# A change to a kernel

A Trainium2 kernel in raw Bass. Each change is traced through the code before it is run; then its result is given, and at the end why.

## The inputs

From the reference program:

~~~python
kernel_name = 'mk_adaln_d1_jaxref_r8_7fcaa9'
~~~

The reference program's inputs, by name, type and shape:

~~~text
L0_attn_x: float32 [8, 256, 256]
L0_attn_W_qkv: float32 [8192, 256]
L0_attn_W_z: float32 [4096, 256]
L0_attn_W_b: float32 [32, 256]
L0_attn_W_a: float32 [32, 256]
L0_attn_conv_w: float32 [8192, 4]
L0_attn_dt_bias: float32 [32]
L0_attn_A_log: float32 [32]
L0_attn_norm_w: float32 [128]
L0_attn_W_out: float32 [256, 4096]
L0_ffn_w_gate: float32 [256, 1024]
L0_ffn_w_up: float32 [256, 1024]
L0_ffn_w_down: float32 [1024, 256]
L0_c: float32 [8, 256]
L0_wmod: float32 [256, 1536]
~~~

## The kernel

This version passes the check below. Parts that the changes do not touch are left out, as marked.

~~~python
from collections import namedtuple
from contextlib import ExitStack
import concourse.bass as bass
from concourse import mybir
ALU = mybir.AluOpType
ACT = mybir.ActivationFunctionType
AXX = mybir.AxisListType.X
F32 = mybir.dt.float32
F16 = mybir.dt.float16
P = 128
HP = P // 2
B, T, C = 8, 256, 256
NK, PV = 16, 2
NV = NK * PV
TAPS = 4
# ... lines 16 to 24 left out
STEPS = NK * NB
# ... lines 26 to 34 left out
W_SCALE = 64.0
Y_SCALE = P ** 0.5 / (2.0 * W_SCALE * W_SCALE)
BETA, EG, NEGP, BSUF, KINDS = 0, 1, 2, 3, 4
COLS_READY = 3
QCOLS, ZCOL, OCOL, WCOLS = 512, 1024, 1536, 2048
Step = namedtuple("Step", "hp i")
def adaln_deltanet_ffn(nc, x, wh, nw, wba, dtb, alog, wgate, wup, wdown, cT, wmod, out):
    with ExitStack() as ctx:
# ... lines 43 to 45 left out
        def sig(name):
            if name not in S:
                S[name] = ctx.enter_context(nc.semaphore(name))
            return S[name]
        def need(eng, name, count):
            if count <= 0:
                return
            eng.wait_ge(sig(name), count)
# ... lines 54 to 74 left out
        w_raw = sb("w_raw", [P, WCOLS + 4 * TAPS])
        w16 = sb("w16", [P, 2, 2, WCOLS], F16)
# ... lines 77 to 144 left out
        wg_raw = w_raw[:, 0:WCOLS]
# ... lines 146 to 148 left out
        wg_parts = [w16[:, 0, a].rearrange("p (k n) -> p k n", k=CK) for a in range(2)]
# ... lines 150 to 154 left out
        xn_f = w_raw[:, 0:WCOLS].rearrange("p (t c) -> p t c", c=C)
# ... lines 156 to 170 left out
        def N(s):
            return s.hp * LOOP + s.i
        def head(s):
            return s.hp * 2 + s.i // NB
        def blk(s):
            return s.i % NB
        def par(s):
            return (s.i // NB) % 2
        def ring(s):
            return s.i % 2
        def head_cols(s):
            return slice(head(s) * PV, head(s) * PV + PV)
        def col(kind, s, t, p_):
            h = head(s) * PV + p_
            return cols[:, kind, blk(s) * TL + t, h:h + 1]
# ... lines 186 to 189 left out
        def weights(s, part, lo, hi):
            return w16[:, par(s), part, lo:hi]
# ... lines 192 to 217 left out
        def _(sp):
# ... lines 219 to 228 left out
            sp.dma_start(w_raw[:], wh[0]).then_inc(sig("w_dma"), 16)
            sp.wait_ge(sig("gate_rows"), 5)
            sp.dma_start(gate_store, gate_rows.rearrange("p h c -> p (h c)")).then_inc(sig("gate_dma"), 16)
            def load_weights(head, count):
                need(sp, "w_lo", count * 4)
                need(sp, "wc", count)
                sp.dma_start(w_raw[:], wh[head]).then_inc(sig("w_dma"), 16)
            for head in range(1, NK):
                load_weights(head, head)
            sp.wait_ge(sig("w_lo"), NK * 4)
            sp.wait_ge(sig("wc"), NK)
            sp.dma_start(wg_raw, wgate.rearrange("p k n -> p (k n)")).then_inc(sig("w_dma"), 16)
# ... lines 241 to 276 left out
        def _(pool):
            gp = nc.gpsimd
            cst = sig("pool_const")
            gp.memset(ones[:], 1.0).then_inc(cst, 1)
            gp.memset(mhalf[:], -0.5).then_inc(cst, 1)
            gp.memset(eps[:], EPS_LN).then_inc(cst, 1)
            gp.memset(twoI[:], 2.0).then_inc(cst, 1)
            gp.memset(blockrows, 1.0).then_inc(cst, 1)
            pool.wait_ge(cst, 5)
            made = [5]
            def triangle(dst, src, op, fill, step, mult):
                made[0] += 1
                gp.affine_select(out=dst[:], in_=src[:], compare_op=op, fill=fill, base=0, pattern=[[step, P]],
                                 channel_multiplier=mult).then_inc(cst, 1)
            triangle(ident, ones, ALU.is_equal, 0.0, -1, 1)
            for i, size in enumerate(LEVELS):
                gp.affine_select(out=blockrows[:, i, :], in_=blockrows[:, i, :], compare_op=ALU.is_ge, fill=0.0,
                                 base=0, pattern=[[1, P]], channel_multiplier=-size).then_inc(sig("rows_lower"), 1)
            for i, size in enumerate(LEVELS):
                pool.wait_ge(sig("rows_lower"), i + 1)
                gp.affine_select(out=blockrows[:, i, :], in_=blockrows[:, i, :], compare_op=ALU.is_ge, fill=0.0,
# ... lines 298 to 306 left out
            def layernorm_rstd(b):
                ts = slice(b * TL, b * TL + TL)
                pool.wait_ge(sig("ln_aggr"), (b + 1) * TL)
                gp.tensor_tensor(ve[:, ts], mv[:, ts, 1], eps[:, 0:TL], ALU.add).then_inc(sig("ln_eps"), 1)
                pool.wait_ge(sig("ln_eps"), b + 1)
                gp.tensor_tensor(rstd[:, ts], ve[:, ts], mhalf[:, 0:TL], ALU.pow).then_inc(sig("ln_rstd"), 1)
            for b in range(NB):
                layernorm_rstd(b)
            gp.memset(e_b[:], 0.0).then_inc(sig("eb_clear"), 1)
            gp.tensor_copy(same[:, 0, :], ident16[:]).then_inc(sig("same_ends"), 1)
            gp.tensor_copy(same[:, 7, :], ones[:]).then_inc(sig("same_ends"), 1)
            pool.wait_ge(sig("mask_steps"), 7)
            for i in range(7):
                gp.affine_select(out=mask[:, i, :], in_=mask[:, i, :], compare_op=ALU.is_ge, fill=0.0, base=0,
                                 pattern=[[-1, P]], channel_multiplier=1).then_inc(sig("mask_steps"), 1)
            gp.affine_select(out=maskT1[:], in_=same[:, 1, :], compare_op=ALU.is_ge, fill=0.0, base=0,
                             pattern=[[1, P]], channel_multiplier=-1).then_inc(sig("mask_steps"), 1)
            pool.wait_ge(sig("eb_clear"), 1)
            def decay_operand(s):
# ... lines 326 to 329 left out
                ts = slice(blk(s) * TL, blk(s) * TL + TL)
                for part in range(2):
                    gp.tensor_tensor(by_tiles(g_le[:, part]), over_tiles(le16[:]),
                                     g_cols[:, part, ts, head_cols(s)].unsqueeze(3).broadcast_to([P, TL, PV, P]),
                                     ALU.mult).then_inc(sig("g_le"), 1)
            def queries_low(s):
# ... lines 336 to 339 left out
                gp.tensor_tensor(q16[:, 1].rearrange("p t s -> p (t s)"), cc[:, 1],
                                 q16[:, 0].rearrange("p t s -> p (t s)"), ALU.subtract).then_inc(sig("ql"), 1)
            def key_norm(s):
# ... lines 343 to 345 left out
                gp.tensor_tensor(rn[:], n2m[:, blk(s), 0], mhalf[:, 0:TL], ALU.pow).then_inc(sig("rn"), 1)
            def masked_beta(s):
                n = N(s)
                need(pool, "eb", n)
                if n == 0:
                    pool.wait_ge(sig("cols_ready"), COLS_READY)
                ts = slice(blk(s) * TL, blk(s) * TL + TL)
                gp.tensor_tensor(by_tiles(b_le[:]), over_tiles(le[:]),
                                 cols[:, BETA, ts, head_cols(s)].unsqueeze(3).broadcast_to([P, TL, PV, P]),
                                 ALU.mult).then_inc(sig("b_le"), 1)
            def decay_beta(s):
                n = N(s)
                need(pool, "ex", n * 2 + 2)
                need(pool, "pt", n)
                need(pool, "at", n)
                need(pool, "b_le", n + 1)
                gp.tensor_tensor(e_b[:, :, 1:P + 1], e_raw, b_le[:], ALU.mult).then_inc(sig("eb"), 1)
            def gate_output(s):
                n = N(s)
                need(pool, "zg", n * 2 + 2)
                need(pool, "oo", n + 1)
                need(pool, "o0", n + 1)
                need(pool, "oss", n + 1)
                gp.tensor_tensor(flat(osq[:]), o[:].rearrange("p t v d -> p (t v d)"), flat(zg[:]),
                                 ALU.mult).then_inc(sig("zo"), 1)
            def low_half(s):
                n = N(s)
                need(pool, "ah", n + 1)
                need(pool, "h_ps", (n - 1) * 2)
                gp.tensor_tensor(a_lo[:, ring(s)], at, a_hi[:], ALU.subtract).then_inc(sig("al"), 1)
            def output_scale(s):
                n = N(s)
                need(pool, "oss", n + 1)
                need(pool, "osc", n * 2)
                need(pool, "n2m", n + 1)
                gp.tensor_tensor(osc[:, 0], oss[:], n2m[:, blk(s), 1].unsqueeze(2).broadcast_to([P, TL, PV]),
                                 ALU.add).then_inc(sig("osc"), 1)
                need(pool, "osc", n * 2 + 1)
                need(pool, "go", n)
                gp.tensor_tensor(osc[:, 1].rearrange("p t v -> p (t v)"), osc[:, 0].rearrange("p t v -> p (t v)"),
                                 mhalf[:, 0:U], ALU.pow).then_inc(sig("osc"), 1)
            def scaled_output(s):
                n = N(s)
                need(pool, "osc", n * 2 + 2)
                need(pool, "zo", n + 1)
                need(pool, "gt_ps", n * 2)
                gp.tensor_tensor(go[:], osq[:],
                                 osc[:, 1].rearrange("p t v -> p (t v)").unsqueeze(2).broadcast_to([P, U, P]),
                                 ALU.mult).then_inc(sig("go"), 1)
            def first_inverse(s):
                n = N(s)
                need(pool, "a1", n + 1)
# ... lines 398 to 403 stand in the diff
                gp.tensor_tensor(y_acc[:, j], y_acc[:, j], x_f[j // TL % 2][:, j % TL], ALU.add).then_inc(sig("x2_ready"), 1)
            def hidden_rstd(j):
                pool.wait_ge(sig("ln_aggr"), NT + j + 1)
                need(pool, "xn", NT + j - 7 if j > 7 else 0)
                r_ = slice(j % 8, j % 8 + 1)
                gp.tensor_tensor(f_ve[:, r_], f_mv[:, j % 8, 1:2], eps[:, 0:1], ALU.add).then_inc(sig("ln_eps"), 1)
                pool.wait_ge(sig("ln_eps"), NB + j + 1)
                gp.tensor_tensor(f_rstd[:, r_], f_ve[:, r_], mhalf[:, 0:1], ALU.pow).then_inc(sig("ln_rstd"), 1)
            def hidden_low(j):
                b, ts = j // TL, slice(j % TL * P, j % TL * P + P)
                pool.wait_ge(sig("f_hi"), j + 1)
                gp.tensor_tensor(h16[:, 1, :, b, ts], h_f[:, j % 4], h16[:, 0, :, b, ts], ALU.subtract).then_inc(sig("f_lo"), 1)
            def add_residual(j):
                pool.wait_ge(sig("yo_mul"), j + 1)
                gp.tensor_tensor(yo[j % 2], yo[j % 2], y_acc[:, j], ALU.add).then_inc(sig("yo_ready"), 1)
            def body(s0, s1, s2, s3):
                if s3:
                    gate_output(s3)
                if s1:
                    queries_low(s1)
                    low_half(s1)
                if s3:
                    output_scale(s3)
# ... lines 427 to 432 stand in the diff
                    scaled_output(s3)
                if s0:
                    key_norm(s0)
                    decay_beta(s0)
            def last_bodies(s0, s1, s2, s3):
                gate_output(s3)
                if s2:
                    for j in range(TL):
                        add_input(j)
                if not s2:
                    hidden_low(2)
                    hidden_low(3)
                output_scale(s3)
                scaled_output(s3)
                if s2:
                    for j in range(TL):
                        hidden_rstd(j)
                    hidden_low(0)
                    hidden_low(1)
                if not s2:
                    add_input(TL)
                    hidden_rstd(TL)
            all_steps(pool, body, last_bodies)
            for u in range(UNITS):
                if u >= 3:
                    add_residual(u - 3)
                if 0 < u < NT - 3:
                    hidden_low(u + 3)
                if u + 5 < NT:
                    add_input(u + 5)
                    hidden_rstd(u + 5)
            for j in range(UNITS - 3, UNITS):
                add_residual(j)
        @block.tensor
        def _(pe):
            mm = nc.tensor.matmul
            def m(o_, l_, r_, start=True, stop=True):
                return mm(o_, l_, r_, start=start, stop=stop, skip_group_check=True)
            def tr(o_, i_, id_):
                return nc.tensor.transpose(o_, i_, id_)
            pe.wait_ge(sig("silu_c"), 3)
            pe.wait_ge(sig("cond_dma"), 48)
            for n_ in range(3):
                for kk in range(CK):
                    ins = m(bank[3 + n_][0:B, :], silu_c[:, kk, :], wmod_sb[kk][:, n_ * 512:n_ * 512 + 512],
                            start=(kk == 0), stop=(kk == CK - 1))
                ins.then_inc(sig("mod_ps"), 1)
            pe.wait_ge(sig("setup_dma"), 64)
            pe.wait_ge(sig("pool_const"), 6)
# ... lines 482 to 530 left out
            def project(i, s):
                if i == 0:
                    need(pe, "w_lo", (head(s) + 1) * 4)
                split_product(bP[i % 2][:],
                              [[weights(s, a, c * QCOLS + i * P, c * QCOLS + i * P + P) for a in range(2)] for c in range(CK)],
                              [[h16[:, a, c, blk(s), :] for a in range(2)] for c in range(CK)]).then_inc(sig("proj_ps"), 1)
            def decay_product(h, s):
                need(pe, "g_le", N(s) * 2 + 2)
                us_ = slice(4 * h, 4 * h + 4)
# ... lines 540 to 542 left out
            def z_rows(h, s):
                for t in range(2 * h, 2 * h + 2):
                    ins = split_product(bP[h][:, (t % 2) * C:(t % 2) * C + C],
                                        [[h16[:, a, k, blk(s), t * P:t * P + P] for a in range(2)] for k in range(CK)],
# ... lines 547 to 843 left out
            def expand(bk, parts, u):
                b, q, hh = u // TL, u // 2, u % 2
                ts = slice(q % BG * T, q % BG * T + T)
                for p_ in range(PLANES):
                    cols_ = slice(p_ * C + hh * P, p_ * C + hh * P + P)
# ... lines 849 to 853 left out
            def gate(u):
                pe.wait_ge(sig("f_lo"), (u // 2 + 1) * 2)
                pe.wait_ge(sig("w_lo"), NK * 4 + 4)
# ... lines 857 to 866 left out
            def up(u):
                if u == 0:
                    pe.wait_ge(sig("w_lo"), NK * 4 + 8)
# ... lines 870 to 937 left out
        def _(act):
            A = nc.scalar.activation
            act.wait_ge(sig("cond_dma"), 48)
            A(c_th, cT_sb, ACT.Tanh, scale=0.5).then_inc(sig("silu_c"), 1)
            for n_ in range(3):
                act.wait_ge(sig("mod_ps"), n_ + 1)
                A(mod_rows[:, n_ * 512:n_ * 512 + 512], bank[3 + n_][0:B, :], ACT.Copy).then_inc(sig("mod_copied"), 1)
            act.wait_ge(sig("rows_ps"), 1)
            A(expA, bank[2][:, NV:2 * NV], ACT.Exp).then_inc(sig("rows_ready"), 1)
            A(dtb_b, bank[2][:, 0:NV], ACT.Copy).then_inc(sig("rows_ready"), 1)
            act.wait_ge(sig("modT_ready"), 1)
            for b in range(NB):
                for k in range(CK):
                    act.wait_ge(sig("xnT_ps"), b * CK + k + 1)
                    for g in range(BG):
                        s_ = b * BG + g
                        A(hT[:, b, k, g * T:g * T + T], bank[k][:, g * T:g * T + T], ACT.Identity,
                          scale=modT[:, k * 6 + 1, s_:s_ + 1], bias=modT[:, k * 6, s_:s_ + 1]).then_inc(sig("hT"), 1)
                act.wait_ge(sig("hT"), (b + 1) * CK * BG)
                A(h16[:, 0, :, b, :], hT[:, b], ACT.Copy).then_inc(sig("h_high"), 1)
            act.wait_ge(sig("w_dma"), 16)
            for q in range(4):
                A(w16[:, 0, 0, q * 512:q * 512 + 512], w_raw[:, q * 512:q * 512 + 512], ACT.Copy,
                  scale=W_SCALE).then_inc(sig("w_hi"), 1)
            act.wait_ge(sig("ba_parts"), 2)
            A(ba_exp, ba_neg, ACT.Exp).then_inc(sig("ba_exp"), 1)
            A(ba_one, ba[:, :, 0:NV], ACT.Exp, scale=-1.0).then_inc(sig("ba_exp"), 1)
            act.wait_ge(sig("ba_exp"), 1)
            A(ba_neg, ba_exp, ACT.Ln, bias=1.0).then_inc(sig("ba_ln"), 1)
            act.wait_ge(sig("cum_ps"), 1)
            for i, bk in enumerate((bank[3], bank[6], bank[7])):
                ins = A(cols[:, EG + i], bk[:].rearrange("p (t h) -> p t h", h=NV), ACT.Exp)
            ins.then_inc(sig("cum_exp"), 1)
            def last_tap(i, s):
                n = N(s)
                need(act, "proj_ps", n * 4 + i + 1)
                if i == 0:
                    need(act, "kt_ps", n)
                    need(act, "wc", head(s) + 1)
                elif i == 1:
                    need(act, "kq_ps", n)
                    need(act, "qt_ps", n)
                    need(act, "ql", n)
                else:
                    need(act, "vt_ps", (n - 1) * 2 + i - 1)
                A(cc[:, i], bP[i % 2][:], ACT.Copy, scale=wc[:, par(s), i, 3:4]).then_inc(sig("tap"), 1)
            def split_weights(s):
                if head(s) + 1 >= NK:
                    return
                q, n = blk(s), N(s)
                need(act, "w_dma", (head(s) + 2) * 16)
                if q < 2:
                    need(act, "proj_ps", (n - q) * 4)
                elif q == 2:
# ... lines 992 to 999 stand in the diff
                need(act, "n2", n * 2)
                A(sq[:, i], grid(bB[i]), ACT.Square).then_inc(sig(f"sq{i}"), 1)
            def keys_normed(s):
                n = N(s)
                need(act, "kt_ps", n + 1)
                need(act, "rn", n + 1)
                need(act, "knt_ps", n - 1)
                if n == 0:
                    act.wait_ge(sig("gate_dma"), 16)
                for t in range(TL):
                    A(kn[:, ring(s), t], bB[0][:, t * P:t * P + P], ACT.Copy, scale=rn[:, t:t + 1]).then_inc(sig("kn"), 1)
            def keys_turned(s):
                n = N(s)
                need(act, "knt_ps", n + 1)
                need(act, "kx_ps", n)
                A(k16[:, 0], grid(bB[1]), ACT.Copy).then_inc(sig("kh"), 1)
            def queries_high(s):
                n = N(s)
                need(act, "conv1", n * 3 + 3)
                need(act, "kq_ps", n)
                need(act, "kx_ps", n)
                A(q16[:, 0].rearrange("p t s -> p (t s)"), cc[:, 1], ACT.Copy).then_inc(sig("qh"), 1)
            def cross_kept(s):
                n = N(s)
                need(act, "kx_ps", n + 1)
                need(act, "ks_ps", n - 1)
                need(act, "qs_ps", n - 1)
                A(kx[:, ring(s)].rearrange("p g i s -> p (g i) s"), grid(bB[1]), ACT.Copy).then_inc(sig("kx"), 1)
            def values_turned(p_, s):
                n = N(s)
                need(act, "vt_ps", n * 2 + p_ + 1)
                need(act, "rr", (n - 1) * 4)
                need(act, "u0_ps", n - 1)
                A(v[:, ring(s), :, p_], grid(bB[p_]), ACT.Copy).then_inc(sig("vv"), 1)
            def decay_exp(h, s):
                n = N(s)
                need(act, "e_ps", n * 2 + h + 1)
                need(act, "eb", n)
                A(e_raw[:, 4 * h:4 * h + 4], grid(bP[h]), ACT.Exp).then_inc(sig("ex"), 1)
            def high_half(s):
                n = N(s)
                need(act, "at", n + 1)
                need(act, "al", n)
                A(a_hi[:], at, ACT.Copy).then_inc(sig("ah"), 1)
            def inverse_odds(s):
                n = N(s)
                need(act, "h_ps", (n - 1) * 2)
                A(odds(inv[:, ring(s)]), ident16[:].rearrange("p (b h) -> p b h", h=2)[:, :, 1].unsqueeze(1)
                  .broadcast_to([P, U, HP]), ACT.Copy).then_inc(sig("io"), 1)
            def inverse_left(l, s):
                need(act, "left_ps", N(s) * NL + l + 1)
                A(lefts(inv[:, ring(s)], l), halves(bL[0], l), ACT.Copy).then_inc(sig("x_ready"), 1)
            def inverse_right(l, s):
                need(act, "right_ps", N(s) * NL + l + 1)
                A(rights(invT[:, ring(s)], l), halves(bL[1], l), ACT.Copy).then_inc(sig("xt_ready"), 1)
            def refined(s):
                n = N(s)
                need(act, "u1_ps", n)
                for h in range(2):
                    need(act, "tm_ps", n * 2 + h + 1)
                    A(tt[:, 4 * h:4 * h + 4], grid(bS[h]), ACT.Copy).then_inc(sig("tt"), 1)
            def first_scaled(s):
# ... lines 1062 to 1067 left out
                for g in range(BG):
                    for p_ in range(PV):
                        c_ = (g * PV + p_) * P
                        A(us[:, c_:c_ + P], bS[0][:, c_:c_ + P], ACT.Copy,
                          scale=col(BSUF, s, 2 * g, p_)).then_inc(sig("us"), 1)
            def first_kept(s):
# ... lines 1074 to 1076 left out
                A(u0, bS[0][:], ACT.Copy).then_inc(sig("u0"), 1)
            def first_output(s):
# ... lines 1079 to 1081 left out
                A(o[:].rearrange("p (g c) v d -> p g c (v d)", c=CH)[:, :, 0, :],
                  bS[0][:].rearrange("p (g n) -> p g n", g=BG), ACT.Copy).then_inc(sig("o0"), 1)
            def query_part(s):
# ... lines 1085 to 1087 left out
                for g in range(BG):
                    for p_ in range(PV):
                        c_ = (g * PV + p_) * P
                        A(qs[:, c_:c_ + P], bS[0][:, c_:c_ + P], ACT.Copy,
                          scale=col(EG, s, 2 * g + 1, p_)).then_inc(sig("qs"), 1)
            def second_kept(s):
# ... lines 1094 to 1096 left out
                A(u1, bS[1][:], ACT.Copy).then_inc(sig("u1"), 1)
            def output_squares(s):
# ... lines 1099 to 1103 left out
                A(osq[:], o[:].rearrange("p t v d -> p (t v) d"), ACT.Square).then_inc(sig("osq"), 1)
            def z_tanh(h, s):
# ... lines 1106 to 1108 left out
                A(zth[:, 2 * h:2 * h + 2].rearrange("p t d -> p (t d)"), bP[h][:], ACT.Tanh,
                  scale=0.5 / W_SCALE).then_inc(sig("z_tanh"), 1)
            def output_high(h, s):
# ... lines 1112 to 1114 left out
                A(goT16[:, 0, 4 * h:4 * h + 4], grid(bP[h]), ACT.Copy, scale=nw_sb[:, 0:1]).then_inc(sig("gh"), 1)
            def gate_weights_high():
                act.wait_ge(sig("w_dma"), (NK + 1) * 16)
                need(act, "y_ps", (STEPS - NB) * 2)
                need(act, "z_ps", (STEPS - NB) * 2)
                for q in range(4):
                    qs_ = slice(q * 512, q * 512 + 512)
                    A(w16[:, 0, 0, qs_], wg_raw[:, qs_], ACT.Copy, scale=W_SCALE).then_inc(sig("w_hi"), 1)
            def up_weights_high(lo, hi):
                act.wait_ge(sig("wu_dma"), 16)
                need(act, "e_ps", STEPS * 2)
                for q in range(lo, hi):
                    qs_ = slice(q * 512, q * 512 + 512)
                    A(wu_flat[0][:, qs_], wu_raw[:, qs_], ACT.Copy, scale=W_SCALE).then_inc(sig("w_hi"), 1)
            def hidden_turned(j):
                b, g, ts = j // TL, j // CH, slice(j % TL * P, j % TL * P + P)
# ... lines 1131 to 1136 left out
                for k in range(CK):
                    c_ = (j % 2) * C + k * P
                    A(h_f[:, j % 4, k], bk[:, c_:c_ + P], ACT.Identity, scale=modT[:, k * 6 + 4, g:g + 1],
                      bias=modT[:, k * 6 + 3, g:g + 1]).then_inc(sig("f_hT"), 1)
                act.wait_ge(sig("f_hT"), (j + 1) * CK)
                A(h16[:, 0, :, b, ts], h_f[:, j % 4], ACT.Copy).then_inc(sig("f_hi"), 1)
            def gate_silu(u):
                if u == 0:
                    act.wait_ge(sig("w_lo"), NK * 4 + 8)
                    act.wait_ge(sig("eb"), STEPS)
                need(act, "f_h", u * 2)
                for hf in range(2):
                    act.wait_ge(sig("gate_ps"), u * 2 + hf + 1)
                    A(f_gate[:, hf * 512:hf * 512 + 512], bank[2 + u % 2 * 2 + hf][:], ACT.Silu,
                      scale=1.0 / W_SCALE).then_inc(sig("f_silu"), 1)
            def magnitude(u):
                need(act, "f_adj", u * 3)
                act.wait_ge(sig("f_h"), u * 2 + 2)
                A(f_rank_in, f_h[u % 2], ACT.Abs).then_inc(sig("f_abs"), 1)
            def body(s0, s1, s2, s3):
# ... lines 1157 to 1160 left out
                if s0:
                    split_weights(s0)
# ... lines 1163 to 1259 left out
        def _(dve):
# ... lines 1261 to 1273 left out
            def layernorm(b):
                dve.wait_ge(sig("ln_rstd"), b + 1)
                need(dve, "xnT_ps", (b - 1) * CK)
                for t in range(TL):
                    n_ = b * TL + t
                    V.tensor_scalar(xn[b % 2][:, t, :], x_in[b][:, t, :], mv[:, n_, 0:1], rstd[:, n_:n_ + 1],
                                    ALU.subtract, ALU.mult).then_inc(sig("xn"), 1)
# ... lines 1281 to 1286 left out
            def level_masks():
# ... lines 1288 to 1292 left out
                for i in range(7):
                    V.tensor_tensor(mask[:, i, :], same[:, i, :], same[:, i + 1, :], ALU.subtract).then_inc(sig("mask_steps"), 1)
            def level_masks_diagonal():
# ... lines 1296 to 1298 left out
                V.scalar_tensor_tensor(maskT1[:], ident16[:], 2.0, maskT1[:], ALU.mult, ALU.subtract).then_inc(sig("mask_done"), 1)
                for u in range(U):
                    V.tensor_copy(yl[:, :, u], ident16[:].unsqueeze(1).broadcast_to([P, NL, P])).then_inc(sig("yl_ready"), 1)
            def low_hidden(b):
                dve.wait_ge(sig("h_high"), b + 1)
                V.tensor_tensor(h16[:, 1, :, b, :], hT[:, b], h16[:, 0, :, b, :], ALU.subtract).then_inc(sig("h_split"), 1)
            def guard_gates():
# ... lines 1306 to 1313 left out
                V.tensor_scalar(gate_rows[:, 1], gate_rows[:, 1], 1.0 / W_SCALE, None, ALU.mult).then_inc(sig("gate_rows"), 1)
            def decay_columns():
# ... lines 1316 to 1337 left out
                V.tensor_tensor(g_cols[:, 1], glog, g_cols[:, 0], ALU.subtract).then_inc(sig("g_cols"), 1)
# ... lines 1339 to 1349 left out
            layernorm(0)
            modulation()
            layernorm_stats(1)
            layernorm(1)
            layernorm_stats(2)
            layernorm(2)
            low_hidden(0)
            layernorm_stats(3)
            layernorm(3)
            level_masks()
            for b in range(1, NB):
                low_hidden(b)
            level_masks_diagonal()
            guard_gates()
            dve.wait_ge(sig("w_hi"), 4)
            for q in range(4):
                V.scalar_tensor_tensor(w16[:, 0, 1, q * 512:q * 512 + 512], w_raw[:, q * 512:q * 512 + 512], W_SCALE,
                                       w16[:, 0, 0, q * 512:q * 512 + 512], ALU.mult,
                                       ALU.subtract).then_inc(sig("w_lo"), 1)
            def tap_weights(to):
                raw = w_raw[:, WCOLS:].rearrange("p (b j) -> p b j", j=TAPS)
                V.tensor_scalar(wc[:, to, 0], raw[:, 0], 1.0 / W_SCALE, None, ALU.mult)
                V.tensor_scalar(wc[:, to, 1], raw[:, 1], KQ_SCALE / W_SCALE, None, ALU.mult)
                V.tensor_scalar(wc[:, to, 2:4], raw[:, 2:4], 1.0 / W_SCALE, None, ALU.mult).then_inc(sig("wc"), 1)
            tap_weights(0)
            decay_columns()
            dve.wait_ge(sig("mask_done"), 8)
            dve.wait_ge(sig("yl_ready"), U)
            def convolve(i, j, s):
                n = N(s)
                if j == 1:
                    need(dve, "tap", n * 4 + i + 1)
                else:
                    need(dve, f"conv{i}", n * 3 + j - 1)
                dst = cc[:, i].rearrange("p (g t) -> p g t", g=BG)[:, :, j:T]
                src = bP[i % 2][:].rearrange("p (g t) -> p g t", g=BG)[:, :, 0:T - j]
                V.scalar_tensor_tensor(dst, src, wc[:, par(s), i, 3 - j:4 - j], dst, ALU.mult,
                                       ALU.add).then_inc(sig(f"conv{i}"), 1)
            def squared_norms(i, s):
                n = N(s)
                need(dve, f"sq{i}", n + 1)
                V.tensor_reduce(n2[:, blk(s), i], sq[:, i], AXX, ALU.add).then_inc(sig("n2"), 1)
            def guarded_norms(s):
                n = N(s)
                need(dve, "n2", n * 2 + 2)
                need(dve, "osc", (n - 4) * 2 + 1)
                need(dve, "rn", n - 3)
                V.tensor_scalar(n2m[:, blk(s), 0], n2[:, blk(s), 0], EPS_K2, KQ_SCALE ** -2, ALU.max,
                                ALU.mult).then_inc(sig("n2k"), 1)
                V.tensor_scalar(n2m[:, blk(s), 1], n2[:, blk(s), 1], EPS_K2 * KQ_SCALE ** 2,
                                P * EPS_RMS * KQ_SCALE ** -2, ALU.max, ALU.mult).then_inc(sig("n2m"), 1)
            def split_weights(s):
# ... lines 1402 to 1412 stand in the diff
                need(dve, "kh", N(s) + 1)
                V.tensor_tensor(k16[:, 1], grid(bB[1]), k16[:, 0], ALU.subtract).then_inc(sig("kl"), 1)
            def decayed_keys(s):
                n = N(s)
                need(dve, "kk_ps", n + 1)
                need(dve, "eb", n + 1)
                need(dve, "ah", n)
                need(dve, "al", n)
                V.tensor_tensor(at.rearrange("p (t v) s -> p t v s", v=PV),
                                e_b[:, :, 0:P].rearrange("p (t v) s -> p t v s", v=PV),
                                grid(bB[0]).unsqueeze(2).broadcast_to([P, TL, PV, P]), ALU.mult).then_inc(sig("at"), 1)
            def decayed_queries(s):
                n = N(s)
                need(dve, "kq_ps", n + 1)
                need(dve, "eb", n + 1)
                need(dve, "o1_ps", n - 1)
                V.tensor_tensor(pt[:, ring(s)].rearrange("p (t v) s -> p t v s", v=PV),
                                e_b[:, :, 1:P + 1].rearrange("p (t v) s -> p t v s", v=PV),
                                grid(bB[1]).unsqueeze(2).broadcast_to([P, TL, PV, P]), ALU.mult).then_inc(sig("pt"), 1)
            def unit_system(s):
                n = N(s)
                need(dve, "at", n + 1)
                need(dve, "h_ps", (n - 1) * 2)
                need(dve, "it", n - 1)
                V.tensor_tensor(a1[:, ring(s)], at, ident16[:].unsqueeze(1).broadcast_to([P, U, P]),
                                ALU.add).then_inc(sig("a1"), 1)
            def first_inverse(s):
                n = N(s)
                need(dve, "h_ps", (n - 1) * 2)
                need(dve, "x0_ps", n + 1)
                V.tensor_tensor(evens(inv[:, ring(s)]), bB[0][:].rearrange("p (u b) -> p u b", u=U),
                                mask[:, 0].rearrange("p (b h) -> p b h", h=2)[:, :, 0].unsqueeze(1).broadcast_to([P, U, HP]),
                                ALU.mult).then_inc(sig("iv"), 1)
            def level_rows(l, s):
                n = N(s)
                need(dve, "row_ps", n * NL + l + 1)
                need(dve, "left_ps", (n - 1) * NL + l + 1)
                need(dve, "right_ps", (n - 1) * NL + l + 1)
                n_ = LEVELS[l]
                V.tensor_tensor(lefts(yl[:, l], l), halves(bL[0], l),
                                left(mask[:, l + 1, :], l).unsqueeze(1).broadcast_to([P, U, HP // n_, n_]),
                                ALU.mult).then_inc(sig("ym"), 1)
            def correction(s):
                n = N(s)
                need(dve, "tm_ps", n * 2)
                for h in range(2):
                    need(dve, "h_ps", n * 2 + h + 1)
                    V.tensor_tensor(hm[:, 4 * h:4 * h + 4], twoI[:].unsqueeze(1).broadcast_to([P, 4, P]), grid(bS[h]),
                                    ALU.subtract).then_inc(sig("hm"), 1)
            def second_rest(s):
                n = N(s)
                need(dve, "ks_ps", n + 1)
                need(dve, "u1_ps", n)
                for g in range(BG):
                    for p_ in range(PV):
                        c_, t = (g * PV + p_) * P, 2 * g + 1
                        V.scalar_tensor_tensor(rr[:, c_:c_ + P], bS[1][:, c_:c_ + P],
                                               col(NEGP, s, t, p_), v[:, ring(s), t, p_],
                                               ALU.mult, ALU.add).then_inc(sig("rr"), 1)
            def second_output(s):
                n = N(s)
                need(dve, "o1_ps", n + 1)
                need(dve, "qs", n * 4 + 4)
                need(dve, "zo", n)
                need(dve, "osq", n)
                V.tensor_tensor(o[:].rearrange("p (g c) v d -> p g c (v d)", c=CH)[:, :, 1, :],
                                bS[0][:].rearrange("p (g n) -> p g n", g=BG), qs.rearrange("p (g n) -> p g n", g=BG),
                                ALU.add).then_inc(sig("oo"), 1)
            def output_sums(s):
                n = N(s)
                need(dve, "osq", n + 1)
                need(dve, "osc", (n - 1) * 2 + 1)
                V.tensor_reduce(oss[:].rearrange("p t v -> p (t v)"), osq[:], AXX, ALU.add).then_inc(sig("oss"), 1)
            def z_gate(h, s):
                n = N(s)
                need(dve, "z_tanh", n * 2 + h + 1)
                need(dve, "zo", n)
                V.scalar_tensor_tensor(zg[:, 2 * h:2 * h + 2].rearrange("p t d -> p (t d)"),
                                       zth[:, 2 * h:2 * h + 2].rearrange("p t d -> p (t d)"), 1.0, bP[h][:],
                                       ALU.add, ALU.mult).then_inc(sig("zg"), 1)
            def output_low(h, s):
                n = N(s)
                need(dve, "gh", n * 2 + h + 1)
                V.scalar_tensor_tensor(goT16[:, 1, 4 * h:4 * h + 4], grid(bP[h]), nw_sb[:, 0:1],
                                       goT16[:, 0, 4 * h:4 * h + 4], ALU.mult, ALU.subtract).then_inc(sig("gw"), 1)
            def add_output(h, s):
                n = N(s)
                need(dve, "y_ps", n * 2 + h + 1)
                dst = y_acc[:, blk(s) * TL + 2 * h:blk(s) * TL + 2 * h + 2].rearrange("p t c -> p (t c)")
                if head(s) == 0:
                    V.tensor_copy(dst, bP[h][:]).then_inc(sig("ya"), 1)
                else:
                    need(dve, "ya", (n - NB) * 2 + h + 1)
# ... lines 1506 to 1511 stand in the diff
            def up_weights_low(q):
                dve.wait_ge(sig("w_hi"), NK * 4 + 4 + q + 1)
                need(dve, "left_ps", STEPS * NL)
                need(dve, "right_ps", STEPS * NL)
                qs_ = slice(q * 512, q * 512 + 512)
                V.scalar_tensor_tensor(wu_flat[1][:, qs_], wu_raw[:, qs_], W_SCALE, wu_flat[0][:, qs_], ALU.mult,
                                       ALU.subtract).then_inc(sig("w_lo"), 1)
            def gated(j):
                dve.wait_ge(sig("ya"), (STEPS - NB + j // TL + 1) * 2)
                dve.wait_ge(sig("f_ga"), (j // 8 + 1) * 16)
                V.scalar_tensor_tensor(y_acc[:, j], y_acc[:, j], Y_SCALE, gates_a[:, j // CH], ALU.mult,
                                       ALU.mult).then_inc(sig("x2_mul"), 1)
            def hidden_stats(j):
                dve.wait_ge(sig("x2_ready"), j + 1)
                need(dve, "ln_rstd", NB + j - 7 if j > 7 else 0)
                V.bn_stats(f_stats[:, j % 8], y_acc[:, j]).then_inc(sig("ln_stats"), 1)
                dve.wait_ge(sig("ln_stats"), NT + j + 1)
                V.bn_aggr(f_mv[:, j % 8], f_stats[:, j % 8]).then_inc(sig("ln_aggr"), 1)
            def hidden_normed(j):
                dve.wait_ge(sig("ln_rstd"), NB + j + 1)
                if j == 0:
                    dve.wait_ge(sig("w_lo"), NK * 4 + 4)
                need(dve, "f_xnT_ps", j - 7)
                V.tensor_scalar(xn_f[:, j % 8], y_acc[:, j], f_mv[:, j % 8, 0:1], f_rstd[:, j % 8:j % 8 + 1],
                                ALU.subtract, ALU.mult).then_inc(sig("xn"), 1)
            def hidden_product(u):
                need(dve, "f_abs", u - 1)
                need(dve, "f_s", u - 1)
                if u == 1:
                    dve.wait_ge(sig("knt_ps"), STEPS)
                for hf in range(2):
                    hs = slice(hf * 512, hf * 512 + 512)
                    dve.wait_ge(sig("f_silu"), u * 2 + hf + 1)
                    dve.wait_ge(sig("up_ps"), u * 2 + hf + 1)
                    V.tensor_tensor(f_h[u % 2][:, hs], f_gate[:, hs], bank[6 + hf][:], ALU.mult).then_inc(sig("f_h"), 1)
            def compare(u):
                dve.wait_ge(sig("f_abs"), u + 1)
                need(dve, "f_keep", u)
                a4 = f_rank_in.rearrange("p (f n) -> p f n", f=PLANES)
                V.tensor_tensor(f_adj[:, 1:4], a4[:, 0:3], a4[:, 1:4], ALU.is_ge).then_inc(sig("f_adj"), 1)
                V.tensor_tensor(f_adj[:, 0], a4[:, 0], a4[:, 3], ALU.is_lt).then_inc(sig("f_adj"), 1)
                V.tensor_tensor(f_two, a4[:, 0:2], a4[:, 2:4], ALU.is_ge).then_inc(sig("f_adj"), 1)
            def count(u):
                dve.wait_ge(sig("f_adj"), u * 3 + 3)
                V.scalar_tensor_tensor(f_part[:, 0:2], f_adj[:, 1:3], -1.0, f_two, ALU.add,
                                       ALU.add).then_inc(sig("f_part"), 1)
                V.tensor_tensor(f_part[:, 2], f_adj[:, 3], f_two[:, 0], ALU.subtract).then_inc(sig("f_part"), 1)
                V.tensor_tensor(f_part[:, 3], f_adj[:, 0], f_two[:, 1], ALU.subtract).then_inc(sig("f_part"), 1)
                dve.wait_ge(sig("f_part"), u * 3 + 3)
                need(dve, "f_s", u)
                V.tensor_tensor(f_keep, f_part, f_adj, ALU.subtract).then_inc(sig("f_keep"), 1)
# ... lines 1563 to 1569 left out
                h4 = f_h[u % 2].rearrange("p (f n) -> p f n", f=PLANES)
                s4 = f_s[u % 4].rearrange("p (f n) -> p f n", f=PLANES)
                V.scalar_tensor_tensor(s4, f_keep, 0.0, h4, ALU.is_ge, ALU.mult).then_inc(sig("f_s"), 1)
            def gate_down(j):
                dve.wait_ge(sig("down_ps"), j + 1)
                dve.wait_ge(sig("f_gf"), 32)
                need(dve, f"out_dma_{j % 2}", j // 2 * 16)
                bk = bank[j % 2] if j >= NT - 4 else bank[0]
                V.tensor_tensor(yo[j % 2], bk[:, (j % 2) * C:(j % 2) * C + C], gates_f[:, j // CH],
                                ALU.mult).then_inc(sig("yo_mul"), 1)
            def body(s0, s1, s2, s3):
                if s0:
                    convolve(0, 1, s0)
                if s2:
                    level_rows(5, s2)
                if s0:
                    convolve(0, 2, s0)
                    convolve(1, 1, s0)
                    convolve(0, 3, s0)
                    convolve(1, 2, s0)
                if s2:
                    correction(s2)
                if s0:
                    convolve(1, 3, s0)
                if s1:
                    first_inverse(s1)
                if s0:
                    convolve(2, 1, s0)
                if s1:
                    level_rows(0, s1)
                    if not s0:
                        gate_weights_low(0)
                        gate_weights_low(1)
                if s0:
                    convolve(2, 2, s0)
                    convolve(3, 1, s0)
                    convolve(2, 3, s0)
                    convolve(3, 2, s0)
                    squared_norms(0, s0)
                    convolve(3, 3, s0)
                    squared_norms(1, s0)
                if s2:
                    second_rest(s2)
                if s0:
                    guarded_norms(s0)
                if s1:
                    level_rows(1, s1)
                if s3:
                    output_low(0, s3)
                    output_low(1, s3)
                if s2:
                    second_output(s2)
                if s0:
                    split_weights(s0)
                if s1:
                    if not s0:
                        gate_weights_low(2)
                        gate_weights_low(3)
                    level_rows(2, s1)
                if s0:
                    keys_low(s0)
                if s2:
                    output_sums(s2)
                if s3:
                    add_output(0, s3)
                    add_output(1, s3)
                if s1:
                    level_rows(3, s1)
                if s0:
                    decayed_keys(s0)
                if s1:
                    z_gate(0, s1)
                if s0:
                    unit_system(s0)
                if s1:
                    level_rows(4, s1)
                    z_gate(1, s1)
                    if not s0:
                        for j in range(TL):
                            gated(j)
                if s0:
                    decayed_queries(s0)
            def last_bodies(s0, s1, s2, s3):
                if not s2:
                    hidden_stats(TL)
                    hidden_product(0)
                if s2:
                    level_rows(5, s2)
                    correction(s2)
                    for j in range(TL):
                        hidden_stats(j)
                    for j in range(TL):
                        hidden_normed(j)
                    up_weights_low(0)
                    up_weights_low(1)
                    second_rest(s2)
                    up_weights_low(2)
                    up_weights_low(3)
                output_low(0, s3)
                output_low(1, s3)
                if s2:
                    second_output(s2)
                    output_sums(s2)
                add_output(0, s3)
                add_output(1, s3)
                if s2:
# ... lines 1676 to 1696 left out
def kernel(**inputs):
# ... lines 1698 to 1701 left out
    qd = NK * P
# ... lines 1703 to 1708 left out
    for h in range(NK):
        vs = slice(h * PV * P, (h + 1) * PV * P)
# ... lines 1711 to 1737 left out
~~~

## The check

Each version is built for the chip and then run in the instruction-level simulator with its race detector on. The run must end, and the outputs must be finite and agree with the reference within bounds. A version can fail by a data race, a semaphore race, a deadlock, NaN or inf, wrong values, a read of memory that it has not written, or a refusal by the build. The simulator fills memory that was never written with NaN and refuses most reads of bytes that still belong to an earlier tile.

## Change 1, to the kernel above

~~~diff
--- before.py
+++ after.py
@@ -398,6 +398,15 @@
                 need(pool, "tm_ps", (n - 1) * 2)
                 gp.tensor_tensor(invT[:, ring(s)], maskT1[:].unsqueeze(1).broadcast_to([P, U, P]), a1[:, ring(s)],
                                  ALU.mult).then_inc(sig("it"), 1)
+            def split_weights(s):
+                if head(s) + 1 >= NK:
+                    return
+                q = blk(s)
+                pool.wait_ge(sig("w_lo"), 4)
+                need(pool, "w_hi", (head(s) + 1) * 4 + q + 1)
+                qs_ = slice(q * 512, q * 512 + 512)
+                gp.tensor_tensor(w16[:, 1 - par(s), 1, qs_], w_raw[:, qs_], w16[:, 1 - par(s), 0, qs_],
+                                 ALU.subtract).then_inc(sig("w_lo"), 1)
             def add_input(j):
                 pool.wait_ge(sig("x2_mul"), j + 1)
                 pool.wait_ge(sig(f"f_x_{j // TL % 2}"), (j // TL // 2 + 1) * 16)
@@ -427,6 +436,7 @@
                 if s1:
                     first_inverse(s1)
                 if s0:
+                    split_weights(s0)
                     decay_operand(s0)
                     masked_beta(s0)
                 if s3:
@@ -992,8 +1002,10 @@
                     need(act, "z_ps", (n - q) * 2)
                 else:
                     need(act, "y_ps", (n - q) * 2)
-                A(w16[:, 1 - par(s), 0, q * 512:q * 512 + 512], w_raw[:, q * 512:q * 512 + 512], ACT.Copy,
-                  scale=W_SCALE).then_inc(sig("w_hi"), 1)
+                qs_ = slice(q * 512, q * 512 + 512)
+                A(w_raw[:, qs_], w_raw[:, qs_], ACT.Copy, scale=W_SCALE).then_inc(sig("w_scaled"), 1)
+                act.wait_ge(sig("w_scaled"), head(s) * 4 + q + 1)
+                A(w16[:, 1 - par(s), 0, qs_], w_raw[:, qs_], ACT.Copy).then_inc(sig("w_hi"), 1)
             def squares(i, s):
                 n = N(s)
                 need(act, ("kt_ps", "qt_ps")[i], n + 1)
@@ -1402,11 +1414,8 @@
                 if head(s) + 1 >= NK:
                     return
                 q, n, to = blk(s), N(s), 1 - par(s)
-                need(dve, "w_hi", (head(s) + 1) * 4 + q + 1)
-                qs_ = slice(q * 512, q * 512 + 512)
-                V.scalar_tensor_tensor(w16[:, to, 1, qs_], w_raw[:, qs_], W_SCALE, w16[:, to, 0, qs_], ALU.mult,
-                                       ALU.subtract).then_inc(sig("w_lo"), 1)
                 if q == 3:
+                    need(dve, "w_dma", (head(s) + 2) * 16)
                     need(dve, "tap", (n - q) * 4)
                     tap_weights(to)
             def keys_low(s):
@@ -1506,6 +1515,7 @@
                     V.tensor_tensor(dst, dst, bP[h][:], ALU.add).then_inc(sig("ya"), 1)
             def gate_weights_low(q):
                 dve.wait_ge(sig("w_hi"), NK * 4 + q + 1)
+                dve.wait_ge(sig("w_lo"), NK * 4)
                 qs_ = slice(q * 512, q * 512 + 512)
                 V.scalar_tensor_tensor(w16[:, 0, 1, qs_], wg_raw[:, qs_], W_SCALE, w16[:, 0, 0, qs_], ALU.mult,
                                        ALU.subtract).then_inc(sig("w_lo"), 1)
~~~

### Trace

1. The hunks, in diff order.
- Pool gains `split_weights(s)`: reads `w_raw[:, qs_]` (F32) and `w16[:, 1 - par(s), 0, qs_]`, writes `w16[:, 1 - par(s), 1, qs_]`, waits `w_lo` and `w_hi`, increments `w_lo`.
- Pool `body` calls it between `first_inverse(s1)` and `decay_operand(s0)`.
- ACT `split_weights`: scales `w_raw[:, qs_]` in place, increments the new `w_scaled`, waits on it, copies to the high half, increments `w_hi`.
- DVE `split_weights`: loses its `w_hi` wait and low-half operation; at q == 3 it gains a `w_dma` wait before `tap_weights(to)`.
- DVE `gate_weights_low`: gains `dve.wait_ge(sig("w_lo"), NK * 4)`.

2. Counts of `w_hi` and `w_scaled`. ACT setup gives `w_hi` = 4. At head 0, q = 0, Pool waits for (0+1)*4+0+1 = 5, the first in-loop copy. At head 7, q = 2 it waits for 35: 4 from setup, 28 from heads 0 to 6, 3 now. At head 14, q = 3 it waits for 64, the last; head 15 returns early in all three functions. `w_scaled` starts at 0; ACT waits for 1, 31 and 60 at those places, each equal to its own increments so far. The counts close.

3. Counts and owners of `w_lo`. DVE setup makes 4. Pool makes 4 per head for heads 0 to 14, giving 4 + 60 = 64 = NK*4. DVE then adds 4 in `gate_weights_low` (to 68) and 4 in `up_weights_low` (to 72). Can increments from two engines meet one wait? Pool's first increment follows `pool.wait_ge(sig("w_lo"), 4)`, so all four DVE increments precede it. DVE's next follows `dve.wait_ge(sig("w_lo"), NK * 4)`, so all Pool increments precede it. PE's `need(pe, "w_lo", (head(s) + 1) * 4)` and SP's `count * 4` fall within one owner's range at a time. No mixed arrival.

4. Reloading `w_raw`. SP waits `w_lo` >= count*4 and `wc` >= count before loading the next head. For head 2 this is `w_lo` >= 8 and `wc` >= 2. `w_lo` = 8 comes after Pool's q = 3 read, which waited `w_hi` = 8, which follows the ACT scale and copy. So ACT's write, ACT's read and Pool's read are all before the DMA. The tap columns `w_raw[:, WCOLS:]` are read by DVE, and `wc` covers them. The gate load waits 64 and 16 and closes in the same way.

5. Is the in-place scaling safe for other readers? ACT waits `need(act, "w_dma", (head(s) + 2) * 16)`; the load behind that value required the previous low halves. Each q touches its own 512 columns, up to 2048 = WCOLS; `tap_weights` reads from WCOLS onwards, so there is no overlap with the concurrent DVE read and the taps stay unscaled. Each column is scaled once per load, since each q occurs once per head. DVE's `split_weights` no longer reads raw weight columns inside the loop. The read-after-write inside ACT has its own `w_scaled` wait.

6. Values. Low was raw*64 - high; now it is scaled - high with scaled = raw*64. Scaling fp32 by 64 is exact barring overflow, and high is the same fp16 rounding. `gate_weights_high` and `gate_weights_low` still apply `W_SCALE` to freshly loaded `wg_raw`, which no loop split scales. Nothing differs.

7. Overwriting `w16[:, 1 - par(s), 1]` while PE reads the old head. ACT waits `proj_ps` (n - q)*4 for q < 2 (columns 0 to 1023), `z_ps` for q = 2, `y_ps` for q = 3, then raises `w_hi`. Pool waits that same `w_hi`, so it inherits the ordering. At head 7, q = 1, n = 29, the wait is 112: all projections of steps 0 to 27, the last readers of the other buffer. ACT rewriting the high half two heads on waits for a DMA that followed Pool's `w_lo`. Closed.

8. What did DVE's lost `w_hi` wait cover? First, `tap_weights(to)` needs loaded columns: head 0, q = 3 now waits `w_dma` >= 32, which is head 1's load. The next load needs `wc` >= 2 from this very operation, so the data cannot be replaced. Second, `wc[:, to]` was read by ACT `last_tap`; `need(dve, "tap", (n - q) * 4)` remains. Third, later DVE operations might have leaned on it: `keys_low` waits `kh`, `output_sums` waits `osq` and `osc`, `add_output` waits `y_ps`, `decayed_keys` waits `kk_ps`, `eb`, `ah`, `al`, `z_gate` waits `z_tanh` and `zo`, `decayed_queries` waits `kq_ps`, `eb`, `o1_ps`. Each names its producer and prior reader itself.

9. Who leaned on `w_lo` as evidence about DVE? PE needs `h16` low halves; `low_hidden` precedes the four setup `w_lo` increments on DVE, and those stay there. For later heads, SP and ACT still see DVE through `wc`, raised at the same place in the q = 3 body. PE's own bank waits are left out, but its `w_lo` wait raises its target only once per head, so per-step bank reuse cannot depend on it.

10. Deadlock. Pool in body n waits `w_hi` from ACT's `split_weights(s0)`, near the start of ACT's body n. That waits the DMA, which needs Pool's and DVE's q = 3 work from the previous head, plus PE counts of (n - q) steps. Does ACT need Pool's later body-n work first? `decay_operand`, `key_norm` and `decay_beta` feed `e_ps`, `rn` and `eb` consumers for s0, while the split's waits, besides the one on ACT's own `w_scaled`, name only `w_dma`, `proj_ps`, `z_ps` and `y_ps` of earlier steps. At q = 3, `y_ps` (n - 3)*2 ends at step n - 4, which is stage 3 of body n - 1. In body 0 the load of head 1 needs setup `w_lo` = 4 and `wc` = 1, both issued by DVE before its loop. The four ACT lines before the split call are left out; nothing printed makes them depend on Pool's new position.

11. Does Pool's placement delay `w_lo` into a cycle? PE's body n + 1 needs `w_lo` from Pool's body n, q = 3. Everything before it in Pool's body n also precedes `decay_operand(s0)`, whose `g_le` PE's `decay_product` for that step already needs. The only added edge is `w_hi`, traced in step 10. No cycle appears.

12. Legality. The Pool `tensor_tensor` has F32 and F16 SBUF inputs and an F16 output, as in Pool's `hidden_low`, and touches no PSUM. The Trainium skill's "GPSIMD Engine Reference" forbids PSUM. The ACT in-place copy is F32 SBUF on identical patterns. No buffer is added; one semaphore name is added, and the total cannot be formed from the printed lines.

13. Weighing. No fault is found. The riskiest new access is ACT's in-place write of `w_raw` beside Pool's read and SP's reload; Pool's `need(pool, "w_hi", (head(s) + 1) * 4 + q + 1)` and SP's `w_lo` wait close it. The shared `w_lo` is handed over by the explicit waits of 4 and 64. The remaining risk is in lines left out. The forecast is a pass.

Verdict before the run: it passes the check (chance of passing: 91 in 100).

### Result

The version passed the check. It also gave the right result on a Trainium2 chip.

## Why change 1 passed

A near version deadlocked:

~~~text
DeadlockException: Deadlock detected!
simulate(): machine quiescent with 28 timeline(s) still parked — deadlock:
  core 0 I-31745: parked on SemWait { wait: SyncWait { sync_type: semaphore, id: 110, ant_name: Some("wc"), wait_mode: sem_ge_imm, wait_value: Some(2), wait_reg: None }, receive_overhead_ns: 8 }
  core 0 I-360: parked on SemWait { wait: SyncWait { sync_type: semaphore, id: 140, ant_name: Some("w_hi"), wait_mode: sem_ge_imm, wait_value: Some(9), wait_reg: None }, receive_overhead_ns: 35 }
[cut]
~~~

From that version to this one:

~~~diff
--- before.py
+++ after.py
@@ -1411,4 +1411,12 @@
                 V.tensor_scalar(n2m[:, blk(s), 1], n2[:, blk(s), 1], EPS_K2 * KQ_SCALE ** 2,
                                 P * EPS_RMS * KQ_SCALE ** -2, ALU.max, ALU.mult).then_inc(sig("n2m"), 1)
+            def split_weights(s):
+                if head(s) + 1 >= NK:
+                    return
+                q, n, to = blk(s), N(s), 1 - par(s)
+                if q == 3:
+                    need(dve, "w_dma", (head(s) + 2) * 16)
+                    need(dve, "tap", (n - q) * 4)
+                    tap_weights(to)
             def keys_low(s):
                 need(dve, "kh", N(s) + 1)
@@ -1622,4 +1630,6 @@
                 if s2:
                     second_output(s2)
+                if s0:
+                    split_weights(s0)
                 if s1:
                     if not s0:
~~~

The low-half arithmetic moves from DVE to Pool, but the tap weights stay on DVE, so releasing `w_raw` still takes two signals. SP reloads only after `need(sp, "w_lo", count * 4)` and `need(sp, "wc", count)`. Pool supplies the first. DVE's `tap_weights(to)` at q == 3, called from `split_weights(s0)` in the DVE body, supplies the second. The added `need(dve, "w_dma", (head(s) + 2) * 16)` replaces the data ordering that the removed `w_hi` wait gave.

The near version lacks both the DVE function and its call. Only the setup `tap_weights(0)` raises `wc`, so it stays at 1. The message shows a wait for `wc` at 2, which is both SP's condition for loading head 2 and ACT's `last_tap` condition at head 1; which of them I-31745 is, the message does not say. It also shows `w_hi` at 9, likely Pool's first split at head 1: (1+1)*4+0+1. ACT produces that increment only after head 2's load.

The two owners of `w_lo` are kept apart by Pool's wait for 4 and DVE's wait for `NK * 4` = 64. The deciding rule, that each awaited count needs its producer, comes from the code and the message.

The trace in hindsight. The forecast was right. Step 8 decided it: it kept `wc` with DVE, with `w_dma` >= 32 before the head 1 taps and `wc` >= 2 before the next load. Steps 3 and 4 supply the 4, 64 and `w_hi` = 8 handovers, and these recount correctly.

Step 11 is false in "The only added edge is `w_hi`": the change also adds Pool's wait for `w_lo` at 4, ACT's `w_scaled` wait, DVE's `w_dma` wait and DVE's `w_lo` wait at 64. Steps 3, 2, 8 and 3 cover those, so the finding stands.

Step 8 overstates in "Each names its producer and prior reader itself": `keys_low` waits only for `kh`. It does not name the prior reader of `k16`. That order comes through ACT's `keys_turned`, which waits for `kx_ps` before it raises `kh`, so the removed `w_hi` wait was not needed there either.

Step 10 rested on the ACT lines left out before the split call, and step 12 on operand types and a semaphore total declared in left-out lines. The pass settles those doubts for this version.

To carry over. When part of a function moves to another engine, list every semaphore the old function raised and confirm that each one still has a called producer reaching the counts its waiters need. Where a semaphore changes owner, check the wait that separates the two owners' increments.
